# A change to a kernel

A Trainium2 kernel in Tile for eight cores. Each change is traced through the code before it is run; then its result is given, and at the end why.

## The inputs

The reference program's inputs, by name, type and shape, before any split over the cores:

~~~text
x: bfloat16 [2, 128, 64, 64]
L0_conv_gn_w: bfloat16 [128]
L0_conv_gn_b: bfloat16 [128]
L0_conv_w_qkv: bfloat16 [384, 128]
L0_conv_b_qkv: bfloat16 [384]
L0_conv_w_proj: bfloat16 [128, 128]
L0_conv_b_proj: bfloat16 [128]
L1_ffn_sigma: bfloat16 [16]
L1_ffn_phi: bfloat16 [4096, 16]
L1_ffn_M_u: bfloat16 [4, 3, 128, 128]
L1_ffn_M_phi_plus: bfloat16 [4, 16, 128, 128]
L1_ffn_M_phi_minus: bfloat16 [4, 16, 128, 128]
L1_ffn_log_weights: bfloat16 [4]
L1_ffn_gumbel: bfloat16 [4]
~~~

## The kernel

This version passes the check below. Lines that stand in the diff are not repeated here, as marked.

~~~python
import numpy as np
import ml_dtypes
import concourse.bass as bass
from concourse import mybir
BF = mybir.dt.bfloat16
F32 = mybir.dt.float32
U32 = mybir.dt.uint32
AF = mybir.ActivationFunctionType
OP = mybir.AluOpType
GROUP = [list(range(8))]
def input_shard_spec():
    return {}
def _tables():
    bf = ml_dtypes.bfloat16
    tb = {}
    dh, h, w = 64, 64, 64
    inv = 1.0 / 10000.0 ** (np.arange(0, dh, 2, dtype=np.float32) / dh)
    fh = np.arange(h, dtype=np.float32)[:, None] * inv[None, :]
    fh_ = np.broadcast_to(fh[:, None, :], (h, w, 32))
    fw_ = np.broadcast_to(fh[None, :, :], (h, w, 32))
    fr = np.concatenate([fh_, fw_], axis=-1).reshape(h * w, dh)
    tb["cos"] = np.repeat(np.cos(fr), 2, axis=1).T.astype(bf)
    tb["sin"] = np.repeat(np.sin(fr), 2, axis=1).T.astype(bf)
    ident = np.eye(128)
    R = np.zeros((128, 128))
    for j in range(64):
        R[2 * j, 2 * j + 1] = -1
        R[2 * j + 1, 2 * j] = 1
    J = np.zeros((128, 128))
    for p in range(64):
        J[p, 64 + p] = -1
        J[64 + p, p] = 1
    E32 = np.zeros((128, 32))
    I64 = np.zeros((128, 64))
    for q in range(128):
        x = q % 32
        E32[q, 15 - x // 2 + 16 * (x % 2)] = 1
        I64[q, q % 64] = 1
    tb["mats"] = np.concatenate([ident, R.T, J.T, E32, I64], axis=1).astype(bf)
    g = np.zeros((128, 128), np.float32)
    for c in range(128):
        g[c, (c // 4) * 4:(c // 4) * 4 + 4] = 0.25
    tb["gmat"] = g
    f = np.arange(32)
    th = 2 * np.pi * (f[:, None] + 0.5) * np.arange(33)[None, :] / 64
    dft = np.stack([np.cos(th), -np.sin(th)], -1)
    tb["dft"] = np.stack([dft[4 * r:4 * r + 4, :32].transpose(1, 0, 2).reshape(256) for r in range(8)]).astype(bf)
    idf = []
    for r in range(8):
        a = np.stack([np.cos(th), -np.sin(th)], 0)[:, :, 4 * r:4 * r + 4] / 32
        idf.append(np.repeat(a.reshape(2, 1, 128), 64, axis=1).reshape(128, 128))
    tb["idft"] = np.stack(idf).astype(np.float32).astype(bf)
    cm = np.zeros((8, 32, 2, 4, 2))
    for r in range(8):
        for half in range(2):
            t = th[4 * r:4 * r + 4, 1:33] if half == 0 else th[4 * r:4 * r + 4, 0:32]
            cm[r, :, half, :, 0] = np.cos(t).T
            cm[r, :, half, :, 1] = -np.sin(t).T
        cm[r, 31, 0] = 0
    tb["cm"] = cm.reshape(8, 32, 16).astype(bf)
    sel = np.zeros((8, 32, 32, 2))
    for r in range(1, 8):
        sel[r, 30, 4 * r - 1, 0] = 1
        sel[r, 31, 4 * r - 1, 1] = 1
    tb["sel"] = sel.reshape(8, 32, 64).astype(bf)
    m = np.zeros((4, 4096))
    for i, fr_ in enumerate((1, 2, 4, 8)):
        m[i, :4096 // fr_] = 1
    tb["mask"] = m.astype(bf)
    return tb
def kernel(tc, ins, outs):
    nc = tc.nc
    out = outs[0]
    tb = {k: nc.inline_tensor(v, name="tb_" + k) for k, v in _tables().items()}
    xin = ins["x"]
    V, S, G, T_, Y = nc.vector, nc.scalar, nc.gpsimd, nc.tensor, nc.sync
    SC = float(1.0 / np.sqrt(32.0))
    pid = nc.sync.partition_id()
    PADF = 128
    dsk = nc.dram_tensor("dsk", [2, PADF + 128 * 128], BF)
    with tc.sbuf_pool(name="cst", bufs=1) as cst, \
         tc.sbuf_pool(name="big", bufs=4) as big, \
         tc.sbuf_pool(name="kvp", bufs=1) as kvp, \
         tc.sbuf_pool(name="wk", bufs=1) as wk, \
# ... lines 85 to 97 stand in the diff
        wq = cst.tile([128, 3, 128], BF, name="wq")
        wp = cst.tile([128, 128], BF, name="wp")
        vecs = cst.tile([128, 6], BF, name="vecs")
        x0 = big.tile([128, 4096], BF, name="b8")
        for c in range(4):
            Y.dma_start(out=x0[:, c * 1024:(c + 1) * 1024], in_=xin[0].rearrange("c h w -> c (h w)")[:, c * 1024:(c + 1) * 1024])
        S.dma_start(out=mats[:], in_=tb["mats"][:, :])
        S.dma_start(out=wq[:], in_=ins["L0_conv_w_qkv"].rearrange("(t o) c -> o t c", o=128))
        S.dma_start(out=gmat[:], in_=tb["gmat"][:, :])
        S.dma_start(out=vecs[:, 0:1], in_=ins["L0_conv_gn_w"].rearrange("(c o) -> c o", o=1))
        S.dma_start(out=vecs[:, 1:2], in_=ins["L0_conv_gn_b"].rearrange("(c o) -> c o", o=1))
        S.dma_start(out=vecs[:, 2:5], in_=ins["L0_conv_b_qkv"].rearrange("(t c) -> c t", c=128))
        S.dma_start(out=wp[:], in_=ins["L0_conv_w_proj"][:, :])
        bp = cst.tile([1, 128], BF, name="bp")
        S.dma_start(out=bp[:], in_=ins["L0_conv_b_proj"].rearrange("(o c) -> o c", o=1))
        cosT = big.tile([128, 4096], BF, name="b8")
        sinT = big.tile([128, 4096], BF, name="b8")
        Y.dma_start(out=cosT[:], in_=tb["cos"][:, :])
        Y.dma_start(out=sinT[:], in_=tb["sin"][:, :])
        cs_o = cst.tile([128, 2, 512], BF, name="cs_o")
        Y.dma_start(out=cs_o[:, 0, :], in_=tb["cos"][:, bass.ds(pid * 512, 512)])
        Y.dma_start(out=cs_o[:, 1, :], in_=tb["sin"][:, bass.ds(pid * 512, 512)])
        xo = []
        for b in range(2):
            t = cst.tile([128, 512], BF, name=f"xo{b}")
            Y.dma_start(out=t[:], in_=xin[b].rearrange("c h w -> c (h w)")[:, bass.ds(pid * 512, 512)])
            xo.append(t)
        x1 = big.tile([128, 4096], BF, name="b8")
        Y.dma_start(out=x1[:], in_=xin[1].rearrange("c h w -> c (h w)"))
        x_sb = [x0, x1]
        ident = mats[:, 0:128]
        rT = mats[:, 128:256]
        jT = mats[:, 256:384]
        e32 = mats[:, 384:416]
# ... lines 132 to 138 stand in the diff
        V.memset(cb[:, 1:2], 1e-5)
        V.memset(cb[:, 2:3], -128.0)
        S.preload_act_table_set("natural_log_exp_and_others")
        wT = cst.tile([128, 6, 128], BF, name="wT")
        bias = cst.tile([128, 4], F32, name="bias")
        p = pm()
        T_.matmul(p[:, 0:256], lhsT=wq[:, 0, :], rhs=mats[:, 0:256], start=True, stop=True)
        T_.matmul(p[:, 256:512], lhsT=wq[:, 1, :], rhs=mats[:, 0:256], start=True, stop=True)
        V.tensor_copy(wT[:, 0:4, :], p[:].rearrange("p (a b) -> p a b", a=4))
        p = pcv()
        T_.matmul(p[:, 0:128], lhsT=wq[:, 2, :], rhs=ident, start=True, stop=True)
        T_.matmul(p[:, 128:256], lhsT=wp[:], rhs=ident, start=True, stop=True)
        T_.matmul(p[:, 256:258], lhsT=rT, rhs=vecs[:, 2:4], start=True, stop=True)
        V.tensor_copy(wT[:, 4:6, :], p[:, 0:256].rearrange("p (a b) -> p a b", a=2))
        V.tensor_copy(bias[:, 0:4:2], vecs[:, 2:4])
        V.tensor_copy(bias[:, 1:4:2], p[:, 256:258])
        be = cst.tile([1, 128], BF, name="be")
        p = pm()
        T_.matmul(p[0:1, 0:128], lhsT=vecs[:, 4:5], rhs=wT[:, 5, :], start=True, stop=True)
        V.tensor_tensor(be[:], p[0:1, 0:128], bp[:], op=OP.add)
# ... lines 159 to 295 stand in the diff
            mx = cst.tile([1, 8], F32, name="mx")
            mi = cst.tile([1, 8], U32, name="mi")
            S.dma_start(out=lb[:, 0:4], in_=ins["L1_ffn_log_weights"].rearrange("(o c) -> o c", o=1))
            S.dma_start(out=lb[:, 4:8], in_=ins["L1_ffn_gumbel"].rearrange("(o c) -> o c", o=1))
            V.memset(lg[:], -3.0e38)
            V.tensor_tensor(lg[:, 0:4], lb[:, 0:4], lb[:, 4:8], op=OP.add)
            V.max_with_indices(mx[:], mi[:], lg[:])
            idx = nc.sync.value_load(mi[0:1, 0:1], min_val=0, max_val=3)
            mp = big.tile([128, 16, 128], BF, name="b8")
            mm = big.tile([128, 16, 128], BF, name="b8")
            Y.dma_start(out=mp[:], in_=ins["L1_ffn_M_phi_plus"][bass.ds(idx, 1)].rearrange("a k d e -> d (a k) e"))
            Y.dma_start(out=mm[:], in_=ins["L1_ffn_M_phi_minus"][bass.ds(idx, 1)].rearrange("a k d e -> d (a k) e"))
            mu = cst.tile([128, 3, 128], BF, name="mu")
            Y.dma_start(out=mu[:], in_=ins["L1_ffn_M_u"][bass.ds(idx, 1)].rearrange("a k d e -> d (a k) e"))
            mk = cst.tile([128, 512], BF, name="mk")
            msrc = tb["mask"][bass.ds(idx, 1), bass.ds(pid * 512, 512)]
            Y.dma_start(out=mk[:], in_=msrc.to_broadcast([128, 512]))
            W = cst.tile([128, 16, 2, 128], BF, name="W")
            G.tensor_tensor(W[:, :, 0, :], mp[:], mm[:], op=OP.add)
            G.tensor_tensor(W[:, :, 1, :], mp[:], mm[:], op=OP.subtract)
            ph = big.tile([32, 128, 16], BF, name="b8")
            S.dma_start(out=ph[:], in_=ins["L1_ffn_phi"].rearrange("(m r) k -> m r k", m=32))
            sg = cst.tile([32, 16], BF, name="sg")
            sgf = cst.tile([32, 16], F32, name="sgf")
            S.dma_start(out=sg[:], in_=ins["L1_ffn_sigma"].rearrange("(o k) -> o k", o=1).to_broadcast([32, 16]))
            S.activation(out=sgf[:], in_=sg[:], func=AF.Ln)
            S.activation(out=sgf[:], in_=sgf[:], func=AF.Exp, scale=0.25)
            V.tensor_tensor(ph[:], ph[:], sgf[:].unsqueeze(1).to_broadcast([32, 128, 16]), op=OP.mult)
            cm = cst.tile([32, 16], BF, name="cm")
            Y.dma_start(out=cm[:], in_=tb["cm"][bass.ds(pid, 1)].rearrange("a m n -> (a m) n"))
            ext = big.tile([16, 2, 16, 64], BF, name="b8")
            for ch in range(4):
                p = pm()
                T_.matmul(p[0:16, :], lhsT=cm[:], rhs=ph[:, ch * 32:(ch + 1) * 32, :].rearrange("m r k -> m (r k)"), start=True, stop=True)
                for eo in range(2):
                    V.tensor_copy(ext[:, eo, :, ch * 16:(ch + 1) * 16], p[0:16, :].rearrange("p (i two k) -> p two k i", two=2, k=16)[:, eo])
            for eo in range(2):
                for half in range(2):
                    dst = bass.AP(dsk, eo * (PADF + 16384) + PADF + half * 64, [[2048, 8], [128, 16], [1, 64]])
                    Y.dma_start(out=dst, in_=ext[8 * half:8 * half + 8, eo, :, :])
            zpad = bass.AP(dsk, 0, [[PADF + 16384, 2], [1, PADF]])
            Y.dma_start(out=zpad, in_=zer[0:2, 0:PADF])
            Tt = cst.tile([128, 2, 4, 16, 2, 64], BF, name="Tt")
            for f in range(4):
                for slot in range(2):
                    tmp = big.tile([128, 2, 16, 128], BF, name="b8")
                    for par in range(2):
                        eo = slot if par == 0 else 1 - slot
                        sh = 1 if (par == 1 and slot == 0) else 0
                        src = bass.AP(dsk, eo * (PADF + 16384) + PADF + f * 4096 - sh - 63, [[1, 64], [1, 4096]])
                        Y.dma_start(out=tmp[64 * par:64 * par + 64].rearrange("p a b c -> p (a b c)"), in_=src)
                    V.tensor_copy(Tt[:, slot, f].rearrange("p k c x -> p c k x"), tmp[:, :, :, 64:128])
            dc = cst.tile([128, 256], BF, name="dc")
            Y.dma_start(out=dc[:], in_=tb["dft"][bass.ds(pid, 1), :].to_broadcast([128, 256]))
            D = cst.tile([128, 32, 258], BF, name="D")
            for j in range(32):
                G.tensor_tensor(D[:, j, 0:256].rearrange("p (f x) -> p f x", x=32), e32.unsqueeze(1).to_broadcast([128, 8, 32]), dc[:, 8 * j:8 * j + 8].unsqueeze(2).to_broadcast([128, 8, 32]), op=OP.mult)
            Y.dma_start(out=D[96:128, :, 256:258], in_=tb["sel"][bass.ds(pid, 1)].rearrange("a q (j x) -> (a q) j x", x=2))
            ic = cst.tile([128, 128], BF, name="ic")
            Y.dma_start(out=ic[:], in_=tb["idft"][bass.ds(pid, 1)].rearrange("a c n -> (a c) n"))
            I = cst.tile([128, 128, 64], BF, name="I")
# ... lines 357 to 419 stand in the diff
~~~

## The check

Each version is built for the chip and then run in the instruction-level simulator with its race detector on. The run must end, and the outputs must be finite and agree with the reference within bounds. A version can fail by a data race, a semaphore race, a deadlock, NaN or inf, wrong values, a read of memory that it has not written, or a refusal by the build. The simulator fills memory that was never written with NaN and refuses most reads of bytes that still belong to an earlier tile. Tile gives a tile its slot at its first write; tiles of one tag take their slots in the order in which the code first writes them, while other ready work may be reordered; a deadlock over slots is found when the kernel is built.

## Change 1, to the kernel above

~~~diff
--- before.py
+++ after.py
@@ -85,13 +85,13 @@
          tc.sbuf_pool(name="rot", bufs=2) as rot, \
          tc.sbuf_pool(name="pp", bufs=3) as pp, \
          tc.psum_pool(name="ps", bufs=2) as psS, \
+         tc.psum_pool(name="pm", bufs=2) as psM, \
          tc.psum_pool(name="pa", bufs=1) as psA:
         def stile():
             return psS.tile([128, 1024], F32, name="S")
         def pm(shape=None, dt=F32):
-            return psA.tile(shape or [128, 512], dt, name="pm")
-        def pcv(shape=None, dt=F32):
-            return psA.tile(shape or [128, 512], dt, name="pcv")
+            return psM.tile(shape or [128, 512], dt, name="pm")
+        pcv = pm
         x_sb, xo_raw = [], []
         mats = cst.tile([128, 480], BF, name="mats")
         gmat = cst.tile([128, 128], F32, name="gmat")
@@ -132,7 +132,7 @@
         i64 = mats[:, 416:480]
         ones = cst.tile([128, 128], BF, name="ones")
         V.memset(ones[:], 1.0)
-        zer = cst.tile([128, 264], BF, name="zer")
+        zer = cst.tile([128, 128], BF, name="zer")
         V.memset(zer[:], 0.0)
         cb = cst.tile([128, 4], F32, name="cb")
         V.memset(cb[:, 0:1], 1e-6)
@@ -159,137 +159,184 @@
         def rsqrt_ln(dst, var, bias_ap, scale=1.0):
             S.activation(out=dst, in_=var, func=AF.Ln, bias=bias_ap, scale=scale)
             S.activation(out=dst, in_=dst, func=AF.Exp, scale=-0.5)
-        KV = []
-        def prep(b):
+        def prep_stats(b):
             st = wk.tile([128, 8, 6], F32, name=f"st{b}")
             for c in range(8):
                 V.bn_stats(st[:, c, :], x_sb[b][:, c * 512:(c + 1) * 512])
             mv = wk.tile([128, 8], F32, name=f"mv{b}")
             V.bn_aggr(mv[:, 0:2], st[:].rearrange("p a b -> p (a b)"))
             V.scalar_tensor_tensor(mv[:, 1:2], mv[:, 0:1], mv[:, 0:1], mv[:, 1:2], op0=OP.mult, op1=OP.add)
+            yield
             p = pm()
             T_.matmul(p[:, 0:2], lhsT=gmat[:], rhs=mv[:, 0:2], start=True, stop=True)
             V.tensor_copy(mv[:, 2:4], p[:, 0:2])
             V.scalar_tensor_tensor(mv[:, 4:5], mv[:, 2:3], mv[:, 2:3], mv[:, 3:4], op0=OP.mult, op1=OP.subtract)
+            yield
             n = 4.0 * 4096.0
             rsqrt_ln(mv[:, 5:6], mv[:, 4:5], cb[:, 0:1], scale=-n / (n - 1.0))
             V.tensor_tensor(mv[:, 6:7], mv[:, 5:6], vecs[:, 0:1], op=OP.mult)
             V.scalar_tensor_tensor(mv[:, 7:8], mv[:, 2:3], mv[:, 6:7], vecs[:, 1:2], op0=OP.mult, op1=OP.subtract)
-            A, nB = mv[:, 6:7], mv[:, 7:8]
-            V.tensor_scalar(xo[b][:], xo[b][:], A, nB, op0=OP.mult, op1=OP.subtract)
-            kv = kvp.tile([128, 2, 4096], BF, name=f"kv{b}")
+            V.tensor_scalar(xo[b][:], xo[b][:], mv[:, 6:7], mv[:, 7:8], op0=OP.mult, op1=OP.subtract)
+            stat[b] = (mv[:, 6:7], mv[:, 7:8])
+        stat, kvs, qs = {}, {}, {}
+        def rope(dst, xsl, wi, bi, cs, sn):
+            pk, pr = pm(), pm()
+            T_.matmul(pk[:], lhsT=wT[:, wi, :], rhs=xsl, start=True, stop=True)
+            T_.matmul(pr[:], lhsT=wT[:, wi + 1, :], rhs=xsl, start=True, stop=True)
+            t1 = rot.tile([128, 512], BF, name="t1")
+            t2 = rot.tile([128, 512], BF, name="t2")
+            V.scalar_tensor_tensor(t1[:], pk[:], bias[:, bi:bi + 1], cs, op0=OP.add, op1=OP.mult)
+            V.scalar_tensor_tensor(t2[:], pr[:], bias[:, bi + 1:bi + 2], sn, op0=OP.add, op1=OP.mult)
+            V.tensor_tensor(dst, t1[:], t2[:], op=OP.add)
+        def prep_q(b):
             q = wk.tile([128, 512], BF, name=f"q{b}")
-            def rope(dst, xsl, wi, bi, cs, sn):
-                pk, pr = pm(), pcv()
-                T_.matmul(pk[:], lhsT=wT[:, wi, :], rhs=xsl, start=True, stop=True)
-                T_.matmul(pr[:], lhsT=wT[:, wi + 1, :], rhs=xsl, start=True, stop=True)
-                t1 = rot.tile([128, 512], BF, name="t1")
-                t2 = rot.tile([128, 512], BF, name="t2")
-                V.scalar_tensor_tensor(t1[:], pk[:], bias[:, bi:bi + 1], cs, op0=OP.add, op1=OP.mult)
-                V.scalar_tensor_tensor(t2[:], pr[:], bias[:, bi + 1:bi + 2], sn, op0=OP.add, op1=OP.mult)
-                V.tensor_tensor(dst, t1[:], t2[:], op=OP.add)
             rope(q[:], xo[b][:], 0, 0, cs_o[:, 0, :], cs_o[:, 1, :])
-            for c in range(8):
-                sl = slice(c * 512, (c + 1) * 512)
-                xs = x_sb[b][:, sl]
-                V.tensor_scalar(xs, xs, A, nB, op0=OP.mult, op1=OP.subtract)
-                rope(kv[:, 0, sl], xs, 2, 2, cosT[:, sl], sinT[:, sl])
-                pv = pm()
-                for i in range(4):
-                    T_.matmul(pv[:, i * 128:(i + 1) * 128], lhsT=x_sb[b][:, c * 512 + i * 128:c * 512 + (i + 1) * 128], rhs=wT[:, 4, :], start=True, stop=True)
-                V.tensor_copy(kv[:, 1, sl], pv[:])
-            return kv, q
-        def layer_norm(src, dst, tag):
+            qs[b] = q
+            kvs[b] = kvp.tile([128, 2, 4096], BF, name=f"kv{b}")
+        def prep_k(b, c):
+            A, nB = stat[b]
+            sl = slice(c * 512, (c + 1) * 512)
+            xs = x_sb[b][:, sl]
+            V.tensor_scalar(xs, xs, A, nB, op0=OP.mult, op1=OP.subtract)
+            rope(kvs[b][:, 0, sl], xs, 2, 2, cosT[:, sl], sinT[:, sl])
+        def prep_v(b, c):
+            sl = slice(c * 512, (c + 1) * 512)
+            pv = pm()
+            for i in range(4):
+                T_.matmul(pv[:, i * 128:(i + 1) * 128], lhsT=x_sb[b][:, c * 512 + i * 128:c * 512 + (i + 1) * 128], rhs=wT[:, 4, :], start=True, stop=True)
+            V.tensor_copy(kvs[b][:, 1, sl], pv[:])
+        def ln_stats(src, mv, rs, i0, i1, tag):
             st = wk.tile([128, 4, 6], F32, name=f"ls{tag}")
-            mv = wk.tile([128, 4, 2], F32, name=f"lm{tag}")
-            rs = wk.tile([128, 4], F32, name=f"lr{tag}")
-            for i in range(4):
+            for i in range(i0, i1):
                 V.bn_stats(st[:, i, :], src[:, i, :])
-            for i in range(4):
+            for i in range(i0, i1):
                 V.bn_aggr(mv[:, i, :], st[:, i, :])
-            rsqrt_ln(rs[:], mv[:, :, 1], cb[:, 1:2])
-            for i in range(4):
+        def ln_apply(src, dst, mv, rs, i0, i1):
+            for i in range(i0, i1):
                 V.tensor_scalar(dst[:, i, 0:128], src[:, i, :], mv[:, i, 0:1], rs[:, i:i + 1], op0=OP.subtract, op1=OP.mult)
-        def transpose4(dst, src, ps_fn):
-            pt = ps_fn([128, 512], BF)
-            for i in range(4):
-                T_.transpose(pt[:, i * 128:(i + 1) * 128], src[:, i, 0:128], ident)
+        def transpose_to(dst, src, i0, i1):
+            n = (i1 - i0) * 128
+            pt = pm([128, n], BF)
+            for i in range(i0, i1):
+                T_.transpose(pt[:, (i - i0) * 128:(i - i0 + 1) * 128], src[:, i, 0:128], ident)
             V.tensor_copy(dst, pt[:])
         def gather(dst, src):
             with tc.collective(replica_groups=GROUP, shared_outs=[dst], sems=1) as cc:
                 (recv,) = cc.sems
                 cc.remote_dma_broadcast_einops(dst, src, remote_sem=recv, repeat="R p f -> S p R f")
                 cc.wait_inc(recv, 16, acquire=[dst])
-        def stage0(b, kv, q):
-            av = psA.tile([128, 512], F32, name="av")
-            den = psA.tile([128, 512], F32, name="den")
-            for s in range(32):
-                for hp in range(2):
-                    sp = stile()
-                    for j in range(2):
-                        h = 2 * hp + j
-                        T_.matmul(sp[:, j * 512:(j + 1) * 512], lhsT=kv[32 * h:32 * h + 32, 0, s * 128:(s + 1) * 128], rhs=q[32 * h:32 * h + 32, :], start=True, stop=True)
-                    P = pp.tile([128, 1024], BF, name="P")
-                    S.activation(out=P[:], in_=sp[:], func=AF.Exp, scale=SC)
-                    for j in range(2):
-                        h = 2 * hp + j
-                        T_.matmul(av[32 * h:32 * h + 32, :], lhsT=kv[:, 1, s * 128 + 32 * h:s * 128 + 32 * h + 32], rhs=P[:, j * 512:(j + 1) * 512], start=(s == 0), stop=(s == 31), skip_group_check=True, tile_position=(0, 32 * h))
-                        T_.matmul(den[32 * h:32 * h + 32, :], lhsT=ones[:, 0:32], rhs=P[:, j * 512:(j + 1) * 512], start=(s == 0), stop=(s == 31), skip_group_check=True, tile_position=(0, 32 * h))
-            rec = wk.tile([128, 512], F32, name="rec")
-            S.activation(out=rec[:], in_=den[:], func=AF.Ln)
-            S.activation(out=rec[:], in_=rec[:], func=AF.Exp, scale=-1.0)
-            a = wk.tile([128, 512], BF, name="a")
-            V.tensor_tensor(a[:], av[:], rec[:], op=OP.mult)
-            pt = pm()
-            for i in range(4):
+        def job0(b, half, s, box):
+            def qk():
+                sp = stile()
+                for h in (0, 2, 1, 3):
+                    T_.matmul(sp[:, (h % 2) * 256 + (h // 2) * 512:(h % 2) * 256 + (h // 2) * 512 + 256], lhsT=kvs[b][32 * h:32 * h + 32, 0, s * 128:(s + 1) * 128], rhs=qs[b][32 * h:32 * h + 32, half * 256:half * 256 + 256], start=True, stop=True)
+                box[s] = sp
+            def ex():
+                P = pp.tile([128, 1024], BF, name="P")
+                S.activation(out=P[:], in_=box[s][:], func=AF.Exp, scale=SC)
+                box[s] = P
+            def av():
+                if s == 0:
+                    box["acc"] = psA.tile([128, 512], F32, name="acc")
+                    T_.matmul(box["acc"][:], lhsT=zer[:, 0:128], rhs=wT[:, 0:4, :].rearrange("p a b -> p (a b)"), start=True, stop=False, skip_group_check=True)
+                acc, P = box["acc"], box[s]
+                for dn in range(2):
+                    for h in range(4):
+                        lh = ones[:, 0:32] if dn else kvs[b][:, 1, s * 128 + 32 * h:s * 128 + 32 * h + 32]
+                        T_.matmul(acc[32 * h:32 * h + 32, dn * 256:dn * 256 + 256], lhsT=lh, rhs=P[:, h * 256:(h + 1) * 256], start=False, stop=(s == 31 and dn == 1), skip_group_check=True, tile_position=(0, 32 * h))
+                if s == 31:
+                    box["o"] = wk.tile([128, 512], F32, name="o0")
+                    V.tensor_copy(box["o"][:], acc[:])
+            return qk, ex, av
+        def post0(b, half, box, res):
+            o = box["o"]
+            S.activation(out=o[:, 256:512], in_=o[:, 256:512], func=AF.Ln)
+            S.activation(out=o[:, 256:512], in_=o[:, 256:512], func=AF.Exp, scale=-1.0)
+            a = wk.tile([128, 256], BF, name="a0")
+            V.tensor_tensor(a[:], o[:, 0:256], o[:, 256:512], op=OP.mult)
+            yield
+            yield
+            if half == 0:
+                res["t"] = wk.tile([128, 4, 128], F32, name=f"t{b}")
+                res["n1"] = wk.tile([128, 2, 516], BF, name="n1")
+                res["mv"] = wk.tile([128, 4, 2], F32, name=f"lma{b}")
+                res["rs"] = wk.tile([128, 4], F32, name=f"lra{b}")
+                res["n1T"] = wk.tile([128, 512], BF, name="n1T")
+                V.memset(res["n1"][:, :, 256:516], 1.0)
+            t, mv, rs = res["t"], res["mv"], res["rs"]
+            i0, i1 = 2 * half, 2 * half + 2
+            pt = pm([128, 2, 128])
+            for i in range(2):
                 sl = slice(i * 128, (i + 1) * 128)
-                T_.matmul(pt[:, sl], lhsT=a[:, sl], rhs=wT[:, 5, :], start=True, stop=False)
-                T_.matmul(pt[:, sl], lhsT=xo[b][:, sl], rhs=ident, start=False, stop=False)
-                T_.matmul(pt[:, sl], lhsT=ones[0:1, :], rhs=be[:], start=False, stop=True)
-            t = wk.tile([128, 4, 128], F32, name=f"t{b}")
-            V.tensor_copy(t[:].rearrange("p a b -> p (a b)"), pt[:])
-            n1 = wk.tile([128, 4, 130], BF, name="n1")
-            V.memset(n1[:, :, 128:130], 1.0)
-            layer_norm(t, n1, f"a{b}")
-            n1T = wk.tile([128, 512], BF, name="n1T")
-            transpose4(n1T[:], n1, pm)
-            aT = wk.tile([128, 8, 512], BF, name="aT")
-            gather(aT[:], n1T[:])
-            aN = wk.tile([128, 8, 520], BF, name="aN")
-            gather(aN[:], n1[:].rearrange("p a b -> p (a b)"))
-            return t, n1T, aT, aN
-        def stage1(b, t, n1T, aT, aN):
-            acc = [psA.tile([128, 2, 129], F32, name="av"), psA.tile([128, 2, 129], F32, name="den")]
-            for k in range(2):
-                T_.matmul(acc[k][:].rearrange("p a b -> p (a b)"), lhsT=zer[:, 0:128], rhs=zer[:, 0:258], start=True, stop=False, skip_group_check=True)
-            for sp_ in range(16):
+                xl = slice(half * 256 + i * 128, half * 256 + (i + 1) * 128)
+                T_.matmul(pt[:, i, :], lhsT=a[:, sl], rhs=wT[:, 5, :], start=True, stop=False)
+                T_.matmul(pt[:, i, :], lhsT=xo[b][:, xl], rhs=ident, start=False, stop=False)
+                T_.matmul(pt[:, i, :], lhsT=ones[0:1, :], rhs=be[:], start=False, stop=True)
+            V.tensor_copy(t[:, i0:i1, :], pt[:])
+            ln_stats(t, mv, rs, i0, i1, f"a{b}")
+            yield
+            yield
+            rsqrt_ln(rs[:, i0:i1], mv[:, i0:i1, 1], cb[:, 1:2])
+            nn = res["n1"][:, half, 256:516].rearrange("p (a b) -> p a b", a=2)
+            for i in range(2):
+                V.tensor_scalar(nn[:, i, 0:128], t[:, i0 + i, :], mv[:, i0 + i, 0:1], rs[:, i0 + i:i0 + i + 1], op0=OP.subtract, op1=OP.mult)
+            yield
+            yield
+            transpose_to(res["n1"][:, half, 0:256], nn, 0, 2)
+            G.tensor_copy(res["n1T"][:, half * 256:half * 256 + 256], res["n1"][:, half, 0:256])
+            res[f"a{half}"] = wk.tile([128, 8, 516], BF, name=f"n1all{half}")
+            gather(res[f"a{half}"][:], res["n1"][:, half, :])
+        def job1(b, u, box, res):
+            half, r = u // 8, u % 8
+            def qk():
                 ps = stile()
+                al = res[f"a{half}"]
                 for j in range(2):
-                    s = 2 * sp_ + j
-                    T_.matmul(ps[:, j * 512:(j + 1) * 512], lhsT=aT[:, s // 4, (s % 4) * 128:(s % 4 + 1) * 128], rhs=n1T[:], start=True, stop=True)
+                    T_.matmul(ps[:, j * 512:(j + 1) * 512], lhsT=al[:, r, j * 128:(j + 1) * 128], rhs=res["n1T"][:], start=True, stop=True)
+                box[u] = ps
+            def ex():
                 P = pp.tile([128, 1024], BF, name="P")
-                S.activation(out=P[:], in_=ps[:], func=AF.Exp, bias=cb[:, 2:3])
+                S.activation(out=P[:], in_=box[u][:], func=AF.Exp, bias=cb[:, 2:3])
+                box[u] = P
+            def av():
+                if u == 0:
+                    box["acc"] = [psA.tile([128, 3, 129], F32, name="acc"), psA.tile([128, 129], F32, name="cv")]
+                    T_.matmul(box["acc"][0][:].rearrange("p a b -> p (a b)"), lhsT=zer[:, 0:128], rhs=wT[:, 0:4, :].rearrange("p a b -> p (a b)")[:, 0:387], start=True, stop=False, skip_group_check=True)
+                a3, a1 = box["acc"]
+                al, P = res[f"a{half}"], box[u]
                 for j in range(2):
-                    s = 2 * sp_ + j
                     for i in range(4):
-                        T_.matmul(acc[i // 2][:, i % 2, :], lhsT=P[:, j * 512 + i * 128:j * 512 + (i + 1) * 128], rhs=aN[:, s // 4, (s % 4) * 130:(s % 4) * 130 + 129], start=False, stop=(s == 31 and i % 2 == 1), skip_group_check=True)
-            r = wk.tile([128, 4], F32, name="r1")
-            t1 = wk.tile([128, 4, 128], F32, name="t1f")
-            for i in range(4):
-                V.reciprocal(r[:, i:i + 1], acc[i // 2][:, i % 2, 128:129])
-            for i in range(4):
-                V.scalar_tensor_tensor(t1[:, i, :], acc[i // 2][:, i % 2, 0:128], r[:, i:i + 1], t[:, i, :], op0=OP.mult, op1=OP.add)
+                        last = u == 15 and j == 1
+                        T_.matmul(a3[:, i, :] if i < 3 else a1[:], lhsT=P[:, j * 512 + i * 128:j * 512 + (i + 1) * 128], rhs=al[:, r, 256 + j * 130:256 + j * 130 + 129], start=(i == 3 and u == 0 and j == 0), stop=(last and i >= 2), skip_group_check=True)
+                if u == 15:
+                    t1 = wk.tile([128, 4, 128], F32, name="t1f")
+                    rr = wk.tile([128, 4], F32, name="r1")
+                    V.reciprocal(rr[:, 0:3], a3[:, :, 128])
+                    V.reciprocal(rr[:, 3:4], a1[:, 128:129])
+                    for i in range(4):
+                        src = a3[:, i, 0:128] if i < 3 else a1[:, 0:128]
+                        V.scalar_tensor_tensor(t1[:, i, :], src, rr[:, i:i + 1], res["t"][:, i, :], op0=OP.mult, op1=OP.add)
+                    box["t1"] = t1
+            return qk, ex, av
+        def post1(b, box, res):
+            t1 = box["t1"]
+            mv = wk.tile([128, 4, 2], F32, name="lmb")
+            rs = wk.tile([128, 4], F32, name="lrb")
+            ln_stats(t1, mv, rs, 0, 4, "b")
+            yield
+            rsqrt_ln(rs[:], mv[:, :, 1], cb[:, 1:2])
             n2 = wk.tile([128, 4, 128], BF, name="n2")
-            layer_norm(t1, n2, f"b{b}")
-            aN2 = wk.tile([128, 8, 512], BF, name="aN2")
-            gather(aN2[:], n2[:].rearrange("p a b -> p (a b)"))
-            t1b = wk.tile([128, 4, 128], BF, name="a")
-            V.tensor_copy(t1b[:], t1[:])
-            t1T = wk.tile([128, 512], BF, name="t1T")
-            transpose4(t1T[:], t1b, pm)
-            n2T = wk.tile([128, 514], BF, name="n2T")
-            transpose4(n2T[:, 2:514], n2, pm)
-            return t1T, n2T, aN2
+            ln_apply(t1, n2, mv, rs, 0, 4)
+            res["aN2"] = wk.tile([128, 8, 512], BF, name="aN2")
+            gather(res["aN2"][:], n2[:].rearrange("p a b -> p (a b)"))
+            t1b = wk.tile([128, 4, 128], BF, name="t1b")
+            G.tensor_copy(t1b[:], t1[:])
+            yield
+            yield
+            res["t1T"] = wk.tile([128, 512], BF, name="t1T")
+            transpose_to(res["t1T"][:], t1b, 0, 4)
+            res["n2T"] = wk.tile([128, 514], BF, name="n2T")
+            transpose_to(res["n2T"][:, 2:514], n2, 0, 4)
         def stu_prep():
             lg = cst.tile([1, 8], F32, name="lg")
             lb = cst.tile([1, 8], BF, name="lb")
@@ -357,63 +404,183 @@
             for j in range(8):
                 G.tensor_tensor(I[:, 16 * j:16 * j + 16, :], i64.unsqueeze(1).to_broadcast([128, 16, 64]), ic[:, 16 * j:16 * j + 16].unsqueeze(2).to_broadcast([128, 16, 64]), op=OP.mult)
             return W, mu, mk, Tt, D, I
-        def stu(b, W, mu, mk, Tt, D, I, t1T, n2T, aN2):
+        def stu(b, res, tail):
+            W, mu, mk, Tt, D, I = spc
+            t1T, n2T, aN2 = res["t1T"], res["n2T"], res["aN2"]
+            ev = [0]
+            def evac(dst, src):
+                ev[0] += 1
+                if tail and ev[0] % 2 == 0:
+                    S.activation(out=dst, in_=src, func=AF.Copy)
+                else:
+                    V.tensor_copy(dst, src)
             U = wk.tile([128, 8, 2, 4, 16], BF, name="U")
-            for gp in range(2):
-                ptl = [pm([128, 258]), pcv([128, 258])]
+            def dft(groups, tiles):
                 for j in range(32):
+                    for g, pt in zip(groups, tiles):
+                        n = 258 if g == 3 else 256
+                        T_.matmul(pt[:, 0:n], lhsT=aN2[32 * g:32 * g + 32, j // 4, (j % 4) * 128:(j % 4 + 1) * 128], rhs=D[32 * g:32 * g + 32, j, 0:n], start=(j == 0), stop=(j == 31), tile_position=(32 * g, 0))
+                    if j % 4 == 3 and j < 31:
+                        yield "hold"
+                for g, pt in zip(groups, tiles):
+                    evac(U[:, :, :, 3 - g, :], pt[:, 0:256].rearrange("p (f e x) -> p f e x", f=8, e=2))
+                    if g == 3:
+                        V.tensor_copy(n2T[:, 0:2], pt[:, 256:258])
+                yield
+            if tail:
+                sa, sb = stile(), stile()
+                yield from dft((0, 1, 2, 3), (sa[:, 0:512], sa[:, 512:1024], sb[:, 0:512], sb[:, 512:1024]))
+            else:
+                yield from dft((0, 1), (pm(), pm()))
+                yield from dft((2, 3), (pm(), pm()))
+            mO = wk.tile([128, 4, 2, 128], BF, name="mO")
+            aO = kvp.tile([128, 4, 8, 256], BF, name=f"kv{b}")
+            zt = {}
+            def proj2(f, st):
+                c, kk = st // 4, (st % 4) * 2
+                kh, k0 = kk // 4, (kk % 4) * 2
+                if c == 0 and kk % 4 == 0:
+                    zt[f, kh] = big.tile([128, 8, 2, 2, 128], BF, name="b8")
+                z = zt[f, kh]
+                if tail:
+                    sp = stile()
+                    ps = [sp[:, 0:512], sp[:, 512:1024]]
+                else:
+                    ps = [pm()[:], pm()[:]]
+                for u in range(2):
+                    k = 2 * (kk + u)
+                    T_.matmul(ps[u][0:64, :], lhsT=U[:, 2 * f + c, 0, :, :].rearrange("p a b -> p (a b)"), rhs=W[:, k:k + 2, 0:2, :], start=True, stop=True, tile_position=(0, 0))
+                    T_.matmul(ps[u][64:128, :], lhsT=U[:, 2 * f + c, 1, :, :].rearrange("p a b -> p (a b)"), rhs=W[:, k:k + 2, ::-1, :], start=True, stop=True, tile_position=(0, 64))
+                if tail:
+                    evac(z[:, k0:k0 + 4, :, c, :], sp[:].rearrange("p (k s e) -> p k s e", k=4, s=2))
+                else:
                     for u in range(2):
-                        g = 2 * gp + u
-                        n = 258 if g == 3 else 256
-                        T_.matmul(ptl[u][:, 0:n], lhsT=aN2[32 * g:32 * g + 32, j // 4, (j % 4) * 128:(j % 4 + 1) * 128], rhs=D[32 * g:32 * g + 32, j, 0:n], start=(j == 0), stop=(j == 31), tile_position=(32 * g, 0))
-                for u in range(2):
-                    g = 2 * gp + u
-                    V.tensor_copy(U[:, :, :, 3 - g, :], ptl[u][:, 0:256].rearrange("p (f e x) -> p f e x", f=8, e=2))
-                    if g == 3:
-                        V.tensor_copy(n2T[:, 0:2], ptl[u][:, 256:258])
-            mO = wk.tile([128, 4, 2, 128], BF, name="mO")
-            aO = kvp.tile([128, 8, 1024], BF, name=f"kv{b}")
-            for f in range(4):
-                zt = []
-                for kh in range(2):
-                    z = big.tile([128, 8, 2, 2, 128], BF, name="b8")
-                    zt.append(z)
-                    for c in range(2):
-                        for kk in range(4):
-                            k = kh * 8 + kk * 2
-                            p = pm()
-                            T_.matmul(p[0:64, :], lhsT=U[:, 2 * f + c, 0, :, :].rearrange("p a b -> p (a b)"), rhs=W[:, k:k + 2, 0:2, :], start=True, stop=True, tile_position=(0, 0))
-                            T_.matmul(p[64:128, :], lhsT=U[:, 2 * f + c, 1, :, :].rearrange("p a b -> p (a b)"), rhs=W[:, k:k + 2, ::-1, :], start=True, stop=True, tile_position=(0, 64))
-                            V.tensor_copy(z[:, 2 * kk:2 * kk + 2, :, c, :], p[:].rearrange("p (k s e) -> p k s e", k=2, s=2))
-                acc = pcv([128, 2, 2, 128])
-                for slot in range(2):
-                    for k in range(16):
-                        T_.matmul(acc[:, slot, :, :], lhsT=Tt[:, slot, f, k, :, :].rearrange("p c x -> p (c x)"), rhs=zt[k // 8][:, k % 8, slot, :, :], start=(k == 0), stop=(k == 15))
-                ab = rot.tile([128, 2, 2, 128], BF, name="ab")
-                V.tensor_copy(ab[:], acc[:])
+                        evac(z[:, k0 + 2 * u:k0 + 2 * u + 2, :, c, :], ps[u].rearrange("p (k s e) -> p k s e", k=2, s=2))
+            accs = {}
+            def conv4(f, st):
+                slot, k4 = st // 4, (st % 4) * 4
+                if st == 0:
+                    accs[f] = psA.tile([128, 2, 2, 128], F32, name="cv")
+                for k in range(k4, k4 + 4):
+                    T_.matmul(accs[f][:, slot, :, :], lhsT=Tt[:, slot, f, k, :, :].rearrange("p c x -> p (c x)"), rhs=zt[f, k // 8][:, k % 8, slot, :, :], start=(k == 0), stop=(k == 15))
+                if st == 7:
+                    ab = rot.tile([128, 2, 2, 128], BF, name="ab")
+                    evac(ab[:], accs[f][:])
+                    accs[f] = ab
+            def comb(f):
                 po = pm([128, 2, 128])
-                T_.matmul(po[:], lhsT=ident, rhs=ab[:, :, 0, :], start=True, stop=False)
-                T_.matmul(po[:], lhsT=jT, rhs=ab[:, :, 1, :], start=False, stop=True)
+                T_.matmul(po[:], lhsT=ident, rhs=accs[f][:, :, 0, :], start=True, stop=False)
+                T_.matmul(po[:], lhsT=jT, rhs=accs[f][:, :, 1, :], start=False, stop=True)
                 V.tensor_copy(mO[:, f, :, :], po[:])
-            gather(aO[:], mO[:].rearrange("p a b c -> p (a b c)"))
-            acc = pcv([128, 4, 64, 2])
+                gather(aO[:, f], mO[:, f].rearrange("p b c -> p (b c)"))
+            for f in range(5):
+                for st in range(8):
+                    if f < 4:
+                        proj2(f, st)
+                    if f > 0:
+                        conv4(f - 1, st)
+                    if st == 1 and f > 1:
+                        comb(f - 2)
+                    yield
+            comb(3)
+            yield
+            acc = psA.tile([128, 4, 64, 2], F32, name="cv")
             for i in range(3):
                 T_.matmul(acc[:].rearrange("p a b c -> p (a b c)"), lhsT=mu[:, i, :], rhs=n2T[:, 2 - i:514 - i], start=(i == 0), stop=False, skip_group_check=True)
-            for f in range(32):
-                for slot in range(2):
-                    T_.matmul(acc[:, :, :, slot], lhsT=aO[:, f // 4, (f % 4) * 256 + slot * 128:(f % 4) * 256 + slot * 128 + 128], rhs=I[:, 4 * f:4 * f + 4, :], start=False, stop=(f == 31 and slot == 1), skip_group_check=True)
-            o = wk.tile([128, 512], BF, name="a")
+            for f in range(4):
+                for r in range(8):
+                    fg = 4 * r + f
+                    for slot in range(2):
+                        T_.matmul(acc[:, :, :, slot], lhsT=aO[:, f, r, slot * 128:slot * 128 + 128], rhs=I[:, 4 * fg:4 * fg + 4, :], start=False, stop=(f == 3 and r == 7 and slot == 1), skip_group_check=True)
+                    if r % 2 == 1:
+                        yield
+            o = wk.tile([128, 512], BF, name="oT")
             V.tensor_tensor(o[:], acc[:].rearrange("p a b c -> p (a b c)"), mk[:], op=OP.mult)
             V.tensor_tensor(o[:], o[:], t1T[:], op=OP.add)
             ao = wk.tile([128, 8, 512], BF, name="aN2")
             gather(ao[:], o[:])
             Y.dma_start(out=out[b].rearrange("c h w -> c (h w)"), in_=ao[:].rearrange("p a b -> p (a b)"))
-        kq0 = prep(0)
-        s0 = stage0(0, *kq0)
-        kq1 = prep(1)
-        sp = stu_prep()
-        r0 = stage1(0, *s0)
-        stu(0, *sp, *r0)
-        s1 = stage0(1, *kq1)
-        r1 = stage1(1, *s1)
-        stu(1, *sp, *r1)
+        def drain(g):
+            for _ in g:
+                pass
+        drain(prep_stats(0))
+        prep_q(0)
+        prep_k(0, 0)
+        prep_v(0, 0)
+        spc = stu_prep()
+        res = [{}, {}]
+        box0 = {(b, h): {} for b in range(2) for h in range(2)}
+        box1 = [{}, {}]
+        jobs, at = [], {}
+        def add(js):
+            i = len(jobs)
+            jobs.extend(js)
+            return i
+        def when(i, g):
+            at.setdefault(i, []).append(g)
+        def units(*fs):
+            for f in fs:
+                f()
+                yield
+        add([job0(0, 0, s, box0[0, 0]) for s in range(32)])
+        for c in range(1, 8):
+            when(4 * (c - 1), units(lambda c=c: prep_k(0, c), lambda c=c: prep_v(0, c)))
+        i = add([job0(0, 1, s, box0[0, 1]) for s in range(32)])
+        when(i, lambda: post0(0, 0, box0[0, 0], res[0]))
+        when(i, prep_stats(1))
+        when(i + 9, units(lambda: prep_q(1)))
+        for c in range(8):
+            when(i + 10 + 2 * c, units(lambda c=c: prep_k(1, c), lambda c=c: prep_v(1, c)))
+        i = add([job0(1, 0, s, box0[1, 0]) for s in range(16)])
+        when(i, lambda: post0(0, 1, box0[0, 1], res[0]))
+        add([job1(0, u, box1[0], res[0]) for u in range(16)])
+        i = add([job0(1, 0, s, box0[1, 0]) for s in range(16, 32)])
+        when(i, lambda: post1(0, box1[0], res[0]))
+        FILL = i + 10
+        i = add([job0(1, 1, s, box0[1, 1]) for s in range(32)])
+        when(i, lambda: post0(1, 0, box0[1, 0], res[1]))
+        n0 = len(jobs)
+        jobs1 = [job1(1, u, box1[1], res[1]) for u in range(16)]
+        fill, act, hold = None, [], False
+        with tc.manual_schedule(engines={mybir.EngineType.PE, mybir.EngineType.Activation}):
+            def step(i):
+                nonlocal fill, act, hold
+                for g in at.get(i, []):
+                    act.append(g() if callable(g) else g)
+                if not hold:
+                    for g in list(act):
+                        try:
+                            next(g)
+                        except StopIteration:
+                            act.remove(g)
+                if fill is not None:
+                    try:
+                        hold = next(fill) == "hold"
+                    except StopIteration:
+                        fill, hold = None, False
+            jobs[0][0]()
+            jobs[1][0]()
+            for i in range(n0):
+                if i == FILL:
+                    fill = stu(0, res[0], False)
+                jobs[i][1]()
+                if i + 2 < n0:
+                    jobs[i + 2][0]()
+                jobs[i][2]()
+                step(i)
+            while hold:
+                step(-1)
+            while act:
+                step(-1)
+            drain(post0(1, 1, box0[1, 1], res[1]))
+            if fill is not None:
+                drain(fill)
+            jobs1[0][0]()
+            jobs1[1][0]()
+            for i in range(16):
+                jobs1[i][1]()
+                if i + 2 < 16:
+                    jobs1[i + 2][0]()
+                jobs1[i][2]()
+            drain(post1(1, box1[1], res[1]))
+            drain(stu(1, res[1], True))
~~~

### Trace

1. Inventory, in diff order.
- Pools: a new PSUM pool `pm` with bufs=2; `pcv = pm`. Tags `av`, `den` and `pcv` leave `psA`.
- `zer` shrinks to [128, 128].
- `prep` is split into `prep_stats`, `prep_q`, `prep_k`, `prep_v`; `layer_norm` is split into `ln_stats` and `ln_apply`; `transpose4` becomes `transpose_to`.
- `stage0` becomes `job0`/`post0`: tag `acc` in `psA`, four heads in one `S` tile, gathers of 516 columns into `n1all0`/`n1all1`.
- `stage1` becomes `job1`/`post1`: tags `acc` and `cv` in `psA`.
- `stu` becomes a generator: `S` or `pm` tiles, tag `cv`, `aO` gathered per `f`.
- The driver calls `stu_prep()` early, lists jobs in `jobs`, and emits them under `tc.manual_schedule` for PE and Activation.

2. PSUM space. `S` is 1024 fp32, so 2 banks, times 2 buffers, 4 banks. `pm` takes 2. `psA` has tags `acc` (512 fp32 at most, 1 bank) and `cv` (512 fp32 at most, 1 bank), bufs=1. The total is 8 banks of 2 KiB, so it fits exactly.

3. `zer`. The remaining readers are `zer[:, 0:128]` as lhsT and `zer[0:2, 0:PADF]` with PADF = 128. Both lie inside the tile. The opener of `acc` multiplies zeros by `wT[:, 0:4, :]`, which the copy `V.tensor_copy(wT[:, 0:4, :], ...)` wrote, so it writes zeros and sets the bits of all 512 columns. Later matmuls use start=False and accumulate.

4. Layout of n1. Each half holds 256 transposed columns, then 2 × 130. `post0` writes 256:516 to 1.0, the normed values over 0:128 of each 130, then 0:256 through `transpose_to`. All 516 columns are written before the gather. `job1` reads `256 + j*130` for 129 columns, ending at most at 515. The indices hold.

5. `job0` scores. Are row tiles kept off a shared bank? h=0 writes columns 0:256 and h=1 writes 256:512, both in the first bank of `sp`; h=2 and h=3 write the second. Lhs partitions start at 32h, so h=0 and h=1 are different row tiles. The Trainium skill's PSUM page says that different row tiles may not write one bank at the same time, and that software must keep them apart. The order (0, 2, 1, 3) puts one matmul between them, and no wait. The removed code gave each row tile of a pair its own bank. This is a possible bank conflict; whether the simulator models it is not shown.

6. Early `stu_prep()`. Which `b8` slots are free? The pool `big` has bufs=4, and `x0`, `cosT`, `sinT`, `x1` are first written in that order and fill all four. In the old order `stu_prep()` followed `prep(1)`, so their last reads came first. Now the call follows `prep_k(0, 0)` and `prep_v(0, 0)`. The readers `prep_k(0, 1..7)`, `prep_v(0, 1..7)` and all of batch 1 come later. So `mp`, the fifth `b8` tile, waits for `x0`, which is released after `prep_v(0, 7)` at the earliest; `mm` and `ph` need slots too.

7. Is that only a delay? `stu_prep` contains `p = pm()` with `T_.matmul(p[0:16, :], lhsT=cm[:], rhs=ph[...])`. Tiles of tag `pm` are first written in code order, so these four precede `pk, pr = pm(), pm()` of `prep_k(0, 1)`. The cycle is: the `pm` tile of `stu_prep` needs `ph`; `ph` needs a `b8` slot; `x0` needs the matmuls of `prep_k(0, 1)` to finish; those need `pm` tiles that come after. `cosT`, `sinT` and `x1` are held by still later readers. Nothing breaks this cycle, even if PE could hoist other work.

8. Tag `acc` across interleaved jobs. The list puts `job0(1, 0, s)` for s = 0..15, then `job1(0, u)` for u = 0..15, then `job0(1, 0, s)` for s = 16..31. At s = 0 `box["acc"] = psA.tile([128, 512], F32, name="acc")` takes the only `acc` slot. It is used until s = 31, where `V.tensor_copy(box["o"][:], acc[:])` reads it. At u = 0, before s = 16, `job1` makes `psA.tile([128, 3, 129], F32, name="acc")`, same pool, same tag, bufs=1. Its opener must wait for the release.

9. Can PE pass by? The release needs the matmuls of s = 16..31, emitted after `job1`'s opener, and PE is one of the manually scheduled engines, so it keeps the written order. The opener waits on instructions behind it on its own queue. This is a second, independent cycle. First trips are clean: jobs 0..31 and 32..63 take and release `acc` in turn; jobs 64..79 hold it; job 80 blocks.

10. Other slots. The `S` lookahead: `jobs[i + 2][0]()` follows the exp of job i, so two `S` tiles suffice. `pp` with three buffers also suffices. During `hold`, `act` generators are paused, so `dft`'s two `pm` accumulators are not raced by other `pm` users.

11. `cv`: `job1` of batch 0 finishes with it before `stu(0)` starts at FILL; in `stu`, `conv4` evacuates at st = 7, before the next `f`. That tag closes cleanly.

12. `proj2` writes `ps[u][0:64]` and `[64:128]`, column tiles of one bank, which the PSUM page allows. `aO` is 4·8·256·2 = 16384 bytes, equal to the `kv` tile it replaces. No new GpSimd operand is in PSUM: the new copies are between `n1`, `n1T`, `t1` and `t1b`, all SBUF.

13. Ranking. The slot cycles of steps 7 and 9 hold on every schedule, and a deadlock over slots is found when the kernel is built, before any run could meet the possible bank conflict of step 5. The forecast is a deadlock: `stu_prep` needs `b8` slots held by tiles whose readers queue behind its own `pm` tiles, and `job1` of batch 0 needs the single `acc` slot that `job0(1, 0)` still holds.

Verdict before the run: it deadlocks (chance of passing: 4 in 100).

### Result

The version deadlocked.

~~~text
concourse.bass_interp.DeadlockException: Deadlock detected!
Tile n1_2770 (needed by I-2774, InstMemset from kernel.py::265) is waiting for a slot of tag 'n1' (without tag= or offset=, a tile's tag is its name) of pool 'wk' (bufs=1); all of that tag's slots are held by n1_1047.
Tile b8_248 (needed by I-250, InstDMACopy from kernel.py::353) is waiting for a slot of tag 'b8' (without tag= or offset=, a tile's tag is its name) of pool 'big' (bufs=4); all of that tag's slots are held by b8_128, b8_142, b8_143, b8_153.
If the tiles on a line above must be live at the same time, raise bufs= for their tag or give some of them another tag.
Core 0, ins I-251, InstDMACopy from kernel.py::354 deadlocked waiting for instruction I-250, InstDMACopy from kernel.py::353 to start in instruction I-251
Core 0, ins I-253, InstDMACopy from kernel.py::356 deadlocked waiting for instruction I-251, InstDMACopy from kernel.py::354 to start in instruction I-253
Core 0, ins I-255, InstDMACopy from kernel.py::359 deadlocked waiting for instruction I-253, InstDMACopy from kernel.py::356 to start in instruction I-255
Core 0, ins I-257, InstTensorTensor from kernel.py::361 deadlocked waiting for instruction I-250, InstDMACopy from kernel.py::353 to complete in instruction I-257
Core 0, ins I-257, InstTensorTensor from kernel.py::361 deadlocked waiting for instruction I-251, InstDMACopy from kernel.py::354 to complete in instruction I-257
Core 0, ins I-258, InstTensorTensor from kernel.py::362 deadlocked waiting for instruction I-250, InstDMACopy from kernel.py::353 to complete in instruction I-258
Core 0, ins I-258, InstTensorTensor from kernel.py::362 deadlocked waiting for instruction I-251, InstDMACopy from kernel.py::354 to complete in instruction I-258
Core 0, ins I-260, InstDMACopy from kernel.py::364 deadlocked waiting for instruction I-251, InstDMACopy from kernel.py::354 to start in instruction I-260
[cut]
~~~

## Trying a fix

Steps 6 and 7 found this: `b8_248` is `mp`, held out by the four input tiles `b8_128`, `b8_142`, `b8_143`, `b8_153`. The batch 1 line `n1_2770` is likely only downstream. The output is cut; step 9's `acc` cycle needs curing too.

~~~diff
--- before.py
+++ after.py
@@ -301,5 +301,5 @@
             def av():
                 if u == 0:
-                    box["acc"] = [psA.tile([128, 3, 129], F32, name="acc"), psA.tile([128, 129], F32, name="cv")]
+                    box["acc"] = [pm([128, 3, 129]), psA.tile([128, 129], F32, name="cv")]
                     T_.matmul(box["acc"][0][:].rearrange("p a b -> p (a b)"), lhsT=zer[:, 0:128], rhs=wT[:, 0:4, :].rearrange("p a b -> p (a b)")[:, 0:387], start=True, stop=False, skip_group_check=True)
                 a3, a1 = box["acc"]
@@ -508,5 +508,5 @@
         prep_k(0, 0)
         prep_v(0, 0)
-        spc = stu_prep()
+        spc = []
         res = [{}, {}]
         box0 = {(b, h): {} for b in range(2) for h in range(2)}
@@ -530,4 +530,5 @@
         when(i, prep_stats(1))
         when(i + 9, units(lambda: prep_q(1)))
+        when(i + 26, units(lambda: spc.extend(stu_prep())))
         for c in range(8):
             when(i + 10 + 2 * c, units(lambda c=c: prep_k(1, c), lambda c=c: prep_v(1, c)))
~~~

`stu_prep` now follows `prep_v(1, 7)` of step 57 and precedes FILL at 106, so every `b8` reader is written before it. `job1` takes one `pm` buffer over jobs 80 to 95, where no generator uses `pm`, leaving `acc` to `job0`; PSUM stays at 8 banks. Two risks remain: `value_load` and DMAs inside the manual schedule, and the row tiles that share a bank in the scores. Both slot cycles are gone, which outweighs them. Chance of passing: 72 in 100.

The patched version failed with a data race.

~~~text
concourse.bass_interp.WorkerRaceCondition: Worker process crashed during simulation: 1 (exit code 1), 2 (exit code 1), 3 (exit code 1), 4 (exit code 1), 5 (exit code 1), 6 (exit code 1), 7 (exit code 1), 8 (exit code 1)
Worker 1 raised bass_rust.PsumBankConflict: PSUM bank conflict (core 0): PE WRITE(S_231) and the earlier PE WRITE(S_231) both use PSUM bank 0, partitions 0-31, and nothing orders them: the earlier instruction is PE instruction #31 and engine PE is only synchronized with PE instructions through #29. PSUM collision: two Tensor Engine matmuls from different row tiles (stationary operands at SBUF partitions 0 and 32, tiling mode 32x128) write the same PSUM bank quadrant (partitions 0-127 and 0-127) without ordering. The PE array runs different row tiles of one tiling mode concurrently; on trn2 thi [cut]
[cut]
~~~

### A second try, on top of the first

Both slot deadlocks are gone: the version now builds and simulates, and shows the bank conflict of step 5 that they hid. Two PE writes to `S_231`, bank 0, come from row tiles 0 and 32; PE is ordered only through #29, the earlier write being #31. In `qk`, h = 0 fills columns 0:256 and h = 1 fills 256:512 of one bank; h = 2 and 3 repeat this in the second. The order (0, 2, 1, 3) adds no wait. Each bank needs a single row tile until the exp has read it, unless a wait or an explicit drain separates the row tiles. Without more PSUM, each job must take two heads over two key blocks, one head per bank, with the value matmuls and last stop flags following that layout.

~~~diff
--- before.py
+++ after.py
@@ -229,6 +229,8 @@
             def qk():
                 sp = stile()
-                for h in (0, 2, 1, 3):
-                    T_.matmul(sp[:, (h % 2) * 256 + (h // 2) * 512:(h % 2) * 256 + (h // 2) * 512 + 256], lhsT=kvs[b][32 * h:32 * h + 32, 0, s * 128:(s + 1) * 128], rhs=qs[b][32 * h:32 * h + 32, half * 256:half * 256 + 256], start=True, stop=True)
+                for m in range(2):
+                    for j in range(2):
+                        h, kb = 2 * (s % 2) + j, s - s % 2 + m
+                        T_.matmul(sp[:, j * 512 + m * 256:j * 512 + m * 256 + 256], lhsT=kvs[b][32 * h:32 * h + 32, 0, kb * 128:(kb + 1) * 128], rhs=qs[b][32 * h:32 * h + 32, half * 256:half * 256 + 256], start=True, stop=True)
                 box[s] = sp
             def ex():
@@ -242,7 +244,9 @@
                 acc, P = box["acc"], box[s]
                 for dn in range(2):
-                    for h in range(4):
-                        lh = ones[:, 0:32] if dn else kvs[b][:, 1, s * 128 + 32 * h:s * 128 + 32 * h + 32]
-                        T_.matmul(acc[32 * h:32 * h + 32, dn * 256:dn * 256 + 256], lhsT=lh, rhs=P[:, h * 256:(h + 1) * 256], start=False, stop=(s == 31 and dn == 1), skip_group_check=True, tile_position=(0, 32 * h))
+                    for m in range(2):
+                        for j in range(2):
+                            h, kb = 2 * (s % 2) + j, s - s % 2 + m
+                            lh = ones[:, 0:32] if dn else kvs[b][:, 1, kb * 128 + 32 * h:kb * 128 + 32 * h + 32]
+                            T_.matmul(acc[32 * h:32 * h + 32, dn * 256:dn * 256 + 256], lhsT=lh, rhs=P[:, j * 512 + m * 256:j * 512 + m * 256 + 256], start=False, stop=(s >= 30 and dn == 1 and m == 1), skip_group_check=True, tile_position=(0, 32 * h))
                 if s == 31:
                     box["o"] = wk.tile([128, 512], F32, name="o0")
~~~

Jobs s and s + 1 cover key blocks s and s + 1 for heads 0, 1 and then 2, 3, so all 32 jobs sum every pair once and each `S` bank sees one row tile between exps. Key blocks stay inside chunks already prepared, and the split at s = 16 is even. Tile counts and PSUM are unchanged. A second fault deeper in the run, in a gather or in `stu`, stays possible, since only the first matmuls were reached. Chance of passing: 73 in 100.

The patched version passed the check.

The pass confirms the three mends together: no slot deadlock, no bank conflict in the simulator; it was not run on a chip. The `acc` hunk was never tested alone, and no message named that cycle. The patch cures the faults: orders and layouts change, and no check is loosened. The second try's "must" is too strong: a job of one head over four key blocks would also keep each bank to one row tile. It gives up the early start of `stu_prep`, whose PE and Activation work now stands whole at step 58 of the manual order, where both engines may wait.

## Why change 1 failed

The deciding rule for the deadlock is the stated one: a slot is taken at first write, and one tag's tiles are first written in code order. Before the change `stu_prep()` followed `prep(1)`, so the readers of all four `b8` holders came first, and `stage0(0)` ended before `stage1(0)` took its accumulators.

The build stops while the instructions are being ordered, so no program of the first failing version exists and nothing of it reaches a chip.

The second fault has its own rule, from the Trainium skill's PSUM page: different row tiles may not write one PSUM bank at the same time, and software must keep them apart. Within one tile, Tile adds nothing beyond queue order directly between two TensorE accesses to a bank, and the array can run different row tiles together. The removed code gave the two heads of a pair a bank each, and a reuse of the `S` slot waited for the exp that read it.

The trace in hindsight. Steps 6 and 7 decided the first result, and step 5 decided the next one: the simulator does model the bank conflict, which step 5 had left open and step 13 rightly ranked behind the deadlocks. Step 7's `pm` link is sound from the stated order but is not printed by the message.

Steps 8 and 9 found a second cycle on tag `acc`. No printed line shows it: PE likely stalls earlier, so it was not reached. The patched version lacks it, since `job1` takes a `pm` buffer in its place over jobs 80 to 95, when no other code uses that tag.

To carry over. When a block that takes tiles of a shared tag is moved earlier, list the current holders of that tag's slots and their last readers, and check that none of those readers needs a tile of another tag which the moved block takes first. When one job is placed inside another on an engine that keeps the written order, check that the inner job does not need a slot which the outer job holds until after it. When matmuls of several row tiles of one tiling mode are packed into fewer PSUM banks, give each bank quadrant one row tile until a wait or an explicit drain separates it from the next; alternating the issue order is not a wait.
